# A change to a kernel

A Trainium2 kernel in raw Bass for eight cores. Each change is traced through the code before it is run; then its result is given, and at the end why.

## The inputs

From the reference program:

~~~python
kernel_name = 'mk_seq_postln_d1_jaxref_4096_dffe32'
def setup_inputs(seed: int = 0):
    np.random.seed(seed)
    _w = jnp.asarray
    def _L0_attn_setup():
        import jax, jax.numpy as jnp
        import numpy as np
        EMB_DIM = 4096
        N_HEADS = 32
        QKV_DIM = EMB_DIM // N_HEADS
        B, S = (4, 4096)
        key = jax.random.key(seed)
        ks = jax.random.split(key, 7)
        std = 1.0 / np.sqrt(EMB_DIM)
        x = jax.random.normal(ks[0], (B, S, EMB_DIM), dtype=jnp.float32)
        Wq = jax.random.normal(ks[1], (EMB_DIM, QKV_DIM, N_HEADS), dtype=jnp.float32) * std
        bq = jnp.zeros((QKV_DIM, N_HEADS), dtype=jnp.float32)
        Wk = jax.random.normal(ks[2], (EMB_DIM, QKV_DIM, 1), dtype=jnp.float32) * std
        bk = jnp.zeros((QKV_DIM, 1), dtype=jnp.float32)
        Wv = jax.random.normal(ks[3], (EMB_DIM, QKV_DIM, 1), dtype=jnp.float32) * std
        bv = jnp.zeros((QKV_DIM, 1), dtype=jnp.float32)
        return {'x': x, 'Wq': Wq, 'bq': bq, 'Wk': Wk, 'bk': bk, 'Wv': Wv, 'bv': bv}
    _L0_attn_in = _L0_attn_setup()
    def _L0_ffn_setup():
        import jax, jax.numpy as jnp
        import numpy as np
        SCALING = 32.0 / 16.0
        key = jax.random.key(seed)
        ks = jax.random.split(key, 7)
        B, T, D, O, R, E = (4, 2048, 4096, 4096, 16, 8)
        x = jax.random.normal(ks[0], (B, T, D), dtype=jnp.float32)
        base_W = jax.random.normal(ks[1], (O, D), dtype=jnp.float32) * D ** (-0.5)
        base_b = jax.random.normal(ks[2], (O,), dtype=jnp.float32) * 0.01
        router_W = jax.random.normal(ks[3], (2 * E - 1, D), dtype=jnp.float32) * D ** (-0.5)
        router_b = jax.random.normal(ks[4], (2 * E - 1,), dtype=jnp.float32) * 0.01
        A = jax.random.normal(ks[5], (E, R, D), dtype=jnp.float32) * D ** (-0.5)
        Bm = jax.random.normal(ks[6], (E, O, R), dtype=jnp.float32) * R ** (-0.5)
        assigned_idx = 0
        others = [i for i in range(E) if i != assigned_idx]
        expert_map = jnp.array([assigned_idx] * E + others, dtype=jnp.int32)
        return {'x': x, 'base_W': base_W, 'base_b': base_b, 'router_W': router_W, 'router_b': router_b, 'A': A, 'B': Bm, 'expert_map': expert_map}
    _L0_ffn_in = _L0_ffn_setup()
    _d = {
        "L0_attn_x": _L0_attn_in["x"],
        "L0_attn_Wq": _L0_attn_in["Wq"],
        "L0_attn_bq": _L0_attn_in["bq"],
        "L0_attn_Wk": _L0_attn_in["Wk"],
        "L0_attn_bk": _L0_attn_in["bk"],
        "L0_attn_Wv": _L0_attn_in["Wv"],
        "L0_attn_bv": _L0_attn_in["bv"],
        "L0_ffn_base_W": _L0_ffn_in["base_W"],
        "L0_ffn_base_b": _L0_ffn_in["base_b"],
        "L0_ffn_router_W": _L0_ffn_in["router_W"],
        "L0_ffn_router_b": _L0_ffn_in["router_b"],
        "L0_ffn_A": _L0_ffn_in["A"],
        "L0_ffn_B": _L0_ffn_in["B"],
        "L0_ffn_expert_map": _L0_ffn_in["expert_map"],
    }
    _x0 = _d["L0_attn_x"]
    _d["L0_attn_x"] = jax.random.normal(jax.random.fold_in(jax.random.key(seed), 1), (2, 8192, 4096), dtype=_x0.dtype)
    del _x0
    return _d
~~~

## The kernel

This version passes the check below. Parts that the changes do not touch are left out, as marked.

~~~python
from contextlib import ExitStack
import numpy as np
import ml_dtypes
import concourse.bass as bass
import concourse.mybir as mybir
from concourse.bass_utils import run_bass_kernel_spmd
F32 = mybir.dt.float32
BF16 = mybir.dt.bfloat16
I32 = mybir.dt.int32
AF = mybir.ActivationFunctionType
ALU = mybir.AluOpType
AX = mybir.AxisListType
NT = 2048
T = 16
NCH = 32
D = 4096
NHS = 16
HW = 256
SCALE_Q = 1.0 / float(np.sqrt(128.0))
EPS = 1e-5
NQP = 64
QC = 129
KO = NCH * QC
AHEAD = 7
SUMMED = 11
# ... lines 26 to 34 left out
    def inc(self, instr, amount=1):
        instr.then_inc(self.h, amount)
        self.n += amount
        return self.n
# ... lines 39 to 75 left out
        has = [t for t in left[h] if s0 >= 8 * (t + 1) + 6]
# ... lines 77 to 117 left out
SLOT = {h: h % 2 for h in range(14)}
SLOT[14], SLOT[15] = 2, 0
# ... lines 120 to 129 left out
W_TILE = {h: (done_step(FINAL[h - 2]) + 2) // 8 + 1 for h in (9, 10, 11, 12)}
assert max(W_TILE.values()) < T, W_TILE
SUM_AT = {9: W_TILE[9] + 1, 10: W_TILE[10] + 1}
# ... lines 133 to 143 left out
def build_program():
# ... lines 145 to 147 left out
    xt_d = dram("xt", [T, 128, D])
# ... lines 149 to 163 left out
    eye = np.eye(128, dtype=np.float32)
# ... lines 165 to 175 left out
    with st:
        st.enter_context(nc.allow_low_precision(reason="sums in float32, rounded once as stored"))
        mk = lambda name: Sem(nc, st, name)
# ... lines 179 to 181 left out
        def place(at, *what):
            for name, n, dt in what:
                sz = n * (2 if dt is BF16 else 4)
                mem[name] = nc.alloc_sbuf_tensor_at(name, [128, n], dt, offset=at)
                at += (sz + 31) // 32 * 32
            assert at <= top, (what[-1][0], at, top)
            return at
        at = place(base0, ("xT", T * D, BF16))
        wat = at
        at = place(at, ("w0", NCH * HW, BF16), ("w1", NCH * HW, BF16))
        at = place(at, ("wr", SUMMED * HW, BF16), ("std", T, F32), ("ep2", T, F32),
                   ("p2", 2048, BF16))
        place(at - 4096, ("bqs", 32, F32))
        place(at - 4096, ("bn2", T * 54, F32), ("mv2", 2 * T, F32), ("ln2", T, F32),
              ("rs2", T, F32), ("nmn", T, F32), ("nm2", T, F32))
        regQ = at
        at = place(regQ, ("qk", T * 256, BF16))
        place(regQ, *[(f"wqs{i}", 2048, BF16) for i in range(4)])
        regT = at
        at = place(regT + 8192, ("wqk", NCH * 258, BF16), ("wv", NCH * 128, BF16),
                   ("biasqk", 256, F32))
        regV = at
        at = place(regV, ("vT", NT, BF16))
        place(at, *[(f"za{i}", HW, BF16) for i in range(NZA)])
# ... lines 206 to 212 stand in the diff
                   ("qm0", 128, BF16), ("qm1", 128, BF16), ("nm", 128, BF16),
                   ("nmsw", 128, BF16), ("tq0", 128, BF16), ("tq1", 128, BF16))
        after_attention = b1
# ... lines 216 to 221 stand in the diff
        assert b1 <= regV, (b1, regV)
        place(at, ("sr0", 512, BF16), ("sr1", 256, BF16), ("var1", T, F32), ("lnv", T, F32),
              ("rst", T, F32))
        place(at + 2048, ("idm", 128, BF16), ("idf", 128, F32),
              ("sel", 6, F32), ("sxn", T, F32), ("epsc", 1, F32), ("bvc", 1, F32),
              ("bqc", 1, F32), ("kmx", 1, F32), ("kmn", 1, F32))
        c1 = place(regT, ("btb", D, BF16), ("bb8", D, BF16))
        regC = c1
        c1 = place(regC, ("arw", NCH * 143, BF16))
        c1 = place(c1, ("ars0", 143, F32), ("ars1", 143, F32), ("ars2", 143, F32))
        assert c1 <= after_attention, (c1, after_attention)
        c2 = place(regV, ("rbb", 15, F32), ("iota", 120, BF16), ("emi", 15, I32), ("emf", 15, F32),
# ... lines 234 to 239 left out
        place(regC, ("w2", NCH * HW, BF16))
        f1 = regC + NCH * HW * 2
        place(f1, ("tm0", 512, F32), ("tm1", 512, F32), *[(f"yo{i}", 512, F32) for i in range(3)])
        w2at = regC
        w12n = (w2at - (wat + NCH * HW * 2)) // 2 + NCH * HW
        w12h = nc.alloc_sbuf_tensor_at("w12", [128, w12n], BF16, offset=wat + NCH * HW * 2)
        m = {k: v.ap() for k, v in mem.items()}
        rows = [nc.alloc_sbuf_tensor_at(f"row{t}", [128, D], BF16,
                                        offset=base0 + row_home(t) * D * 2).ap() for t in range(T)]
        y8 = [nc.alloc_sbuf_tensor_at(f"y8_{q}", [128, 512], F32,
                                      offset=base0 + 6 * D * 2 + q * 2048).ap() for q in range(8)]
        pS = [st.enter_context(nc.psum_tensor(f"pS{i}", [128, 1024], F32)).ap() for i in range(2)]
        pN = st.enter_context(nc.psum_tensor("pN", [128, 512], F32)).ap()
# ... lines 253 to 255 left out
        pV = [pN, pM]
        xT = m["xT"].rearrange("p (t c n) -> p t c n", t=T, c=NCH)
        W = [m[f"w{i}"].rearrange("p (c n) -> p c n", c=NCH) for i in range(3)]
# ... lines 259 to 263 left out
        qk = m["qk"].rearrange("p (t n) -> p t n", t=T)
        bn2 = m["bn2"].rearrange("p (t n) -> p t n", t=T)
        vT, WRt, idm, idf = m["vT"], m["wr"], m["idm"], m["idf"]
        QE = [m["qe0"], m["qe1"]]
        PB = [m["p0"], m["p1"], m["p2"]]
        KM = [[m["km00"], m["km01"]], [m["km10"], m["km11"]]]
        QM = [m["qm0"], m["qm1"]]
        low_, high_ = m["sel"][:, 0:1], m["sel"][:, 1:2]
        m4_ = [m["sel"][:, 2 + j:3 + j] for j in range(4)]
        def oT(t):
            return qk[:, t, 0:128]
        def hwT(t):
            return qk[:, t, 128:256]
        def slab(h, lo, hi):
            if h in (13, 14):
                return bass.AP(w12h, (h - 13) * (w12n - NCH * HW) + lo * HW,
                               [[w12n, 128], [HW, hi - lo], [1, HW]])
            return W[SLOT[h]][:, lo:hi, :]
        def w12(c):
            return bass.AP(w12h, c * HW, [[w12n, 128], [w12n - NCH * HW, 2], [1, HW]])
# ... lines 284 to 290 stand in the diff
        s_wr = mk("s_wr")
        s_eye = mk("s_eye")
        s_g = mk("s_g"); s_ge = mk("s_ge"); s_gd = mk("s_gd"); s_ga = mk("s_ga")
        s_bd = mk("s_bd")
        r_z = Ring(nc, st, "s_z", 4)
        r_za = Ring(nc, st, "s_za", NZA)
        s_q = mk("s_q"); s_qe = mk("s_qe"); s_vq = mk("s_vq"); s_ve = mk("s_ve")
# ... lines 298 to 303 stand in the diff
        s_ar = mk("s_ar"); s_bt = mk("s_bt"); s_c3 = mk("s_c3"); s_b8 = mk("s_b8")
        s_nmx = mk("s_nmx"); s_er = mk("s_er"); s_hw = mk("s_hw"); s_ht = mk("s_ht")
        s_hte = mk("s_hte")
        s_u = mk("s_u"); s_vv = mk("s_vv"); s_ue = mk("s_ue"); s_vve = mk("s_vve")
        s_c = mk("s_c"); s_ct = mk("s_ct"); s_ca = mk("s_ca")
        s_row = [[mk(f"s_row{t}_{i}") for i in range(2)] for t in range(6)]
        s_mv = mk("s_mv"); s_l2 = mk("s_l2"); s_r2 = mk("s_r2"); s_n2 = mk("s_n2")
        s_y = mk("s_y"); s_yv = mk("s_yv"); r_y = Ring(nc, st, "s_yd", 3); r_y8 = Ring(nc, st, "s_y8", 8)
        def w_landed(eng, h, j):
            eng.wait_ge(s_w[SLOT[h]][j].h, 16 * (TURN[h] + 1))
# ... lines 314 to 322 left out
        with nc.Block() as blk:
            @blk.gpsimd
            def _(g):
                def load_w(h):
                    s = SLOT[h]
                    if h >= 2 and h != 14:
# ... lines 329 to 347 stand in the diff
                            s_wv.inc(g.dma_start(wv[:, cs, :], wv_d[:, cs, :]), 16)
                for half in range(2):
                    cs = slice(16 * half, 16 * half + 16)
                    at_k = KO + 2048 * half
                    s_kv.inc(g.dma_start(m["wqk"][:, at_k:at_k + 2048],
                                         wk_d[:, cs, :].rearrange("p c n -> p (c n)")), 16)
# ... lines 354 to 365 left out
                def km(a):
                    if a >= 2:
                        g.wait_ge(s_s.h, 8 * (a - 1))
                    k_ = qk[:, a, 128:256]
                    s_km.inc(g.tensor_scalar(out=KM[a % 2][0], in0=k_, scalar1=low_, scalar2=high_,
                                             op0=ALU.mult, op1=ALU.add))
                    s_km.inc(g.tensor_scalar(out=KM[a % 2][1], in0=k_, scalar1=high_, scalar2=low_,
                                             op0=ALU.mult, op1=ALU.add))
# ... lines 374 to 387 left out
                def vm(H):
                    a, hf = H // 2, H % 2
                    if H >= 2:
                        g.wait_ge(s_nd.h, 4 * (H - 1))
                    dst = bass.AP(mem[f"vm{H % 2}"], 0, [[512, 128], [132, 4], [32, 4], [1, 4]])
# ... lines 393 to 398 stand in the diff
                    for h in W_TILE:
# ... lines 400 to 406 stand in the diff
                for half in range(2):
                    cs = slice(16 * half, 16 * half + 16)
                    s_ar.inc(g.dma_start(arw[:, cs, :], ar_d[:, cs, :]), 16)
                s_bt.inc(g.dma_start(m["btb"], bt_d), 16)
                s_b8.inc(g.dma_start(m["bb8"], bb_d.unsqueeze(0).to_broadcast([128, D])), 16)
# ... lines 412 to 416 left out
                for i in range(NJ * T):
# ... lines 418 to 424 left out
                    s_ca.inc(g.tensor_tensor(piece, m[f"tm{i % 2}"], piece, ALU.add))
            @blk.sync
            def _(sy):
                s_idm.inc(sy.dma_start(idm, id_h.ap()), 16)
                def store_z(k):
# ... lines 430 to 432 left out
                    ring.issue(sy, z_d[t * 128:t * 128 + 128, h * HW:h * HW + HW], m[zo])
                for k in range(NA):
                    store_z(k)
                    if k == 0:
                        s_bv.inc(sy.dma_start(m["bvc"], bv_d.unsqueeze(1)), 16)
# ... lines 438 to 496 left out
                    r_y8.landed(sy, i)
            @blk.tensor
            def _(te):
                def mm(k, c):
                    kind, h, t, o = JOBS[k]
# ... lines 502 to 516 stand in the diff
                        if c == 2 * h:
                            te.wait_ge(s_eye.h, h + 1)
                    if kind == "ar":
                        ins = te.matmul(out[:, 0:143], xT[:, t, c, :], arw[:, c, :],
                                        start=(c == 0), stop=(c == NCH - 1))
                        if c == NCH - 1:
                            s_g.inc(ins)
                        return
                    ins = te.matmul(out[:, 0:HW], xT[:, t, c, :], W[SLOT[h]][:, c, :],
# ... lines 526 to 528 left out
                    if kind == "d":
# ... lines 530 to 532 left out
                        ins = te.matmul(out[:, 0:HW], hwT(t), m["btb"][:, h * HW:h * HW + HW],
                                        start=False, stop=True)
                    s_g.inc(ins)
                def values(gq):
                    bank = pN if gq % 2 == 0 else pM
# ... lines 538 to 541 left out
                    for c in range(NCH):
                        ins = te.matmul(bank.rearrange("p (t n) -> p t n", t=4), wv[:, c, :],
                                        xT[:, 4 * gq:4 * gq + 4, c, :],
                                        start=(c == 0), stop=(c == NCH - 1))
                    s_vq.inc(ins)
                for k in range(NA):
# ... lines 548 to 551 left out
                    if k == NA - 12:
# ... lines 553 to 555 left out
                        s_bqp.inc(te.matmul(pN[:, 0:128], m["biasqk"][:, 0:128], idf,
# ... lines 557 to 560 left out
                for t in range(T):
                    if t >= 2:
                        te.wait_ge(s_qe.h, t - 1)
                    for c in range(NCH):
                        ins = te.matmul(pS[t % 2][:, 0:2 * QC].rearrange("p (j n) -> p j n", j=2),
                                        xT[:, t, c, :], wqk(c),
                                        start=(c == 0), stop=(c == NCH - 1))
                    s_q.inc(ins)
                def scores(n):
                    a, hf, s = n // 8, (n // 4) % 2, n % 4
                    if s == 0:
                        te.wait_ge(s_km.h, 2 * a + 2)
                        te.wait_ge(s_qx.h, 2 * a + hf + 1)
# ... lines 574 to 577 left out
                    for g in range(4):
                        r = slice(32 * g, 32 * g + 32)
                        ins = te.matmul(pC[g], KM[a % 2][hf][r, :],
                                        QE[hf][r, s * 512:s * 512 + 512], start=True, stop=True)
                    s_s.inc(ins)
                def reduce_p(n):
                    H, s = n // 4, n % 4
                    te.wait_ge(s_ex.h, 2 * n + 2)
                    if s == 0:
                        te.wait_ge(s_vm.h, H + 1)
                        if H == 0:
# ... lines 589 to 595 stand in the diff
                                        PB[n % 3][:, g * 512:g * 512 + 512],
                                        start=(s == 0), stop=(s == 3))
                    s_nd.inc(ins)
                def turn_e(H):
                    te.wait_ge(s_xt.h, H + 1)
                    if H == 0:
                        te.wait_ge(s_id.h, 32)
                        te.wait_ge(s_ve.h, 4)
                    elif H % 2 == 0:
                        te.wait_ge(s_ot.h, H // 2)
                    elif H >= 3:
                        te.wait_ge(s_vs.h, H // 2)
                    else:
                        te.wait_ge(s_dv.h, 1)
                    s_tr.inc(te.transpose(pM[:, 0:128], m[f"e{H % 2}"], idf))
                def mean_o(a):
                    te.wait_ge(s_dv.h, 2 * a + 2)
                    te.wait_ge(s_sx.h, a + 1)
                    te.matmul(pM[:, 0:128], m["onef"], m[f"ou{a % 2}"], start=True, stop=False)
                    s_mn.inc(te.matmul(pM[:, 0:128], m["sxb"], idf, start=False, stop=True))
# ... lines 616 to 622 left out
                def turn_h(t):
# ... lines 624 to 626 left out
                    else:
                        te.wait_ge(s_vs.h, T)
                    s_ht.inc(te.matmul(pM[:, 0:128], m[f"hb{t % 2}"], idm, start=True, stop=True))
                k, c = NA, 0
                for n in range(NSTEP):
                    a, i = n // 8, n % 8
                    scores(n)
                    if n >= 2 and n % 2 == 0:
                        reduce_p(n - 2)
                        reduce_p(n - 1)
                    for x in range(gemm_mms(n)):
                        mm(k, c)
# ... lines 639 to 651 stand in the diff
                reduce_p(NSTEP - 2)
                reduce_p(NSTEP - 1)
                for k in range(NB, NJOB):
                    kind, h, t, o = JOBS[k]
                    for c in range(NCH):
                        mm(k, c)
                        if k == NB and c == 8:
                            var_x(T - 2, 2 * T - 1)
                        if k == NB and c == 28:
                            turn_e(2 * T - 1)
# ... lines 662 to 670 left out
                def unit_u(t):
# ... lines 672 to 677 left out
                    for c in range(NCH):
                        if t == 0:
                            if c % 8 == 0:
                                w_landed(te, 13, c // 8)
                                w_landed(te, 14, c // 8)
                            if c == 26:
                                te.wait_ge(s_eye.h, 14)
                            if c == 28:
                                te.wait_ge(s_eye.h, 15)
# ... lines 687 to 692 left out
                def unit_v(t):
                    out = pV[t % 2][:, 0:HW]
                    if t == 0:
                        te.wait_ge(s_xt.h, 2 * T)
# ... lines 697 to 700 left out
                    for c in range(NCH):
                        if t == 0:
                            if c % 8 == 0:
                                w_landed(te, 15, c // 8)
                            if c == 30:
                                te.wait_ge(s_eye.h, 16)
                        te.matmul(out, xT[:, t, c, :], W[0][:, c, :], start=(c == 0), stop=False)
                        if t >= 2 and c in SLOTS_V:
                            slot(t, len(SLOTS_U) + SLOTS_V.index(c))
                    s_vv.inc(te.matmul(out, hwT(t), m["btb"][:, 15 * HW:16 * HW],
                                       start=False, stop=True))
                def corr(i):
# ... lines 713 to 721 left out
                    for x0, x1, fix in parts:
                        here = bank[:, x0 * HW:x1 * HW]
                        cols = slice(j * 512 + x0 * HW, j * 512 + x1 * HW)
                        ins = te.matmul(here, hwT(t), m["btb"][:, cols], start=True, stop=not fix)
                        if fix:
                            ins = te.matmul(here, oT(t), WRt[:, cols], start=False, stop=True)
                    s_c.inc(ins)
                def slot(t, q):
# ... lines 730 to 736 stand in the diff
                unit_v(1)
                for t in range(2, T):
                    unit_u(t)
                    unit_v(t)
            @blk.scalar
            def _(sc):
                def evict_z(k):
# ... lines 744 to 756 left out
                    s_ge.inc(sc.activation(zo, pF[k % 2][:, 0:HW], AF.Copy))
                def evict_v(gq):
# ... lines 759 to 761 left out
                    bank = pN if gq % 2 == 0 else pM
# ... lines 763 to 775 left out
                def deviation(a):
                    sc.wait_ge(s_vs.h, a + 1)
# ... lines 778 to 843 left out
            def _(v):
                def put(ins):
                    s_v.inc(ins)
                def own():
                    v.wait_ge(s_v.h, s_v.n)
                def eye(h):
                    w_landed(v, h, (2 * h) // 8)
                    if h == 0:
                        v.wait_ge(s_idm.h, 16)
                    if h in (13, 14):
                        at_ = bass.AP(w12h, (h - 13) * (w12n - NCH * HW) + 2 * h * HW,
                                      [[w12n, 128], [HW + 128, 2], [1, 128]])
                    else:
                        at_ = bass.AP(mem[f"w{SLOT[h]}"], 2 * h * HW,
                                      [[NCH * HW, 128], [HW + 128, 2], [1, 128]])
                    s_eye.inc(v.tensor_tensor(at_, at_, idm.unsqueeze(1).to_broadcast([128, 2, 128]),
                                              ALU.add))
                def sum_w(h, j):
                    if j == 0:
                        v.wait_ge(s_eye.h, h + 1)
                        for q in range(4):
# ... lines 865 to 870 stand in the diff
                eye(1)
                for h in range(2):
                    for j in range(4):
                        sum_w(h, j)
                for i in range(NQP):
                    for h in W_BEFORE:
                        if W_BEFORE[h] == i:
                            eye(h)
                    c, half = i // 2, i % 2
                    r_wq.landed(v, i)
                    src = m[f"wqs{i % 4}"].rearrange("p (d h) -> p d h", h=32)
                    at_q = QC * c + 64 * half
                    s_wqr.inc(v.reduce_sum(m["wqk"][:, at_q:at_q + 64], src, axis=AX.X))
                    if i == 24:
                        v.wait_ge(s_bq.h, 16)
                        put(v.reduce_sum(m["bqc"], m["bqs"], axis=AX.X))
                        own()
                        s_bqr.inc(v.tensor_copy(m["biasqk"][:, 0:128],
                                                m["bqc"].to_broadcast([128, 128])))
                    for h in W_BEFORE:
                        if i - W_BEFORE[h] in (0, 3, 6, 9):
                            sum_w(h, (i - W_BEFORE[h]) // 3)
                swap = [(x + 16) % 32 for x in range(32)]
                def prep(a):
                    q_, k_ = qk[:, a, 0:128], qk[:, a, 128:256]
                    put(v.tensor_reduce(m["kmx"], k_, axis=AX.X, op=ALU.max, negate=True))
                    put(v.tensor_reduce(m["kmn"], k_, axis=AX.X, op=ALU.min, negate=True))
                    own()
                    put(v.tensor_scalar(out=m["t1q"], in0=q_, scalar1=m["kmx"], scalar2=None,
                                        op0=ALU.mult))
                    own()
                    put(v.scalar_tensor_tensor(m["nm"], q_, m["kmn"], m["t1q"], ALU.mult, ALU.min))
                    own()
                    put(v.stream_shuffle(m["nmsw"], m["nm"], swap))
                    own()
                    put(v.tensor_scalar(out=m["tq0"], in0=m["nmsw"], scalar1=high_, scalar2=None,
                                        op0=ALU.mult))
                    put(v.tensor_scalar(out=m["tq1"], in0=m["nmsw"], scalar1=low_, scalar2=None,
                                        op0=ALU.mult))
# ... lines 910 to 917 stand in the diff
                        v.wait_ge(s_s.h, 8 * (a - 1) + 4 * hf + 4)
                    s_qx.inc(v.tensor_tensor(
                        QE[hf].rearrange("p (j d) -> p j d", j=16),
                        QM[hf].unsqueeze(1).to_broadcast([128, 16, 128]),
                        m["dmask" if a else "dmask0"].rearrange("p (j d) -> p j d", j=16),
                        ALU.mult))
                v.wait_ge(s_bqp.h, 1)
                put(v.tensor_copy(m["biasqk"][:, 0:128], pN[:, 0:128]))
                own()
# ... lines 927 to 929 left out
                for t in range(T):
                    v.wait_ge(s_q.h, t + 1)
                    put(v.tensor_scalar(out=m["sxn"][:, t:t + 1], in0=pS[t % 2][:, 128:129],
                                        scalar1=-1.0 / D, scalar2=None, op0=ALU.mult))
                    both = pS[t % 2][:, 0:2 * QC].rearrange("p (j n) -> p j n", j=2)
                    s_qe.inc(v.tensor_tensor(qk[:, t, :].rearrange("p (j n) -> p j n", j=2),
                                             both[:, :, 0:128],
                                             m["biasqk"].rearrange("p (j n) -> p j n", j=2),
                                             ALU.add))
                    if t == 2:
                        eye(7)
                    if t == 10:
                        eye(8)
                    if t in (3, 5, 7, 9):
                        sum_w(7, (t - 3) // 2)
                    if t in (11, 13):
                        sum_w(8, (t - 11) // 2)
                    if t == 12:
                        v.wait_ge(s_qe.h, T - 3)
                        v.wait_ge(s_ve.h, 4)
                        v.wait_ge(s_c2.h, 16)
                        prep(0)
                    if t >= 14:
                        expand(0, t - 14)
                v.wait_ge(s_qe.h, T)
# ... lines 955 to 972 stand in the diff
                    both = pM[:, 0:128].rearrange("p (g c) -> p g c", g=4)
                    rc = m["rc"].rearrange("p (g c) -> p g c", g=4)
                    put(v.reciprocal(rc, both[:, :, 16:32]))
# ... lines 976 to 986 stand in the diff
                def fold(a):
                    v.wait_ge(s_ot.h, a + 1)
                    v.wait_ge(s_g.h, RAWEND[a] + 1)
                    s_fold.inc(v.tensor_tensor(xT[:, a, :, :], xT[:, a, :, :],
                                               oT(a).unsqueeze(1).to_broadcast([128, NCH, 128]),
                                               ALU.add))
                def squares(a):
                    v.wait_ge(s_fold.h, a + 1)
                    if a >= 1:
                        v.wait_ge(s_vs.h, a)
                    sq, half = m["sq"], m["sr0"]
                    for i in range(2):
                        src = xT[:, a, 16 * i:16 * i + 16, :]
                        own()
                        put(v.tensor_tensor(sq.rearrange("p (c n) -> p c n", c=16), src, src,
                                            ALU.mult))
                        own()
                        put(v.tensor_tensor(sq[:, 0:1024], sq[:, 0:1024], sq[:, 1024:2048],
                                            ALU.add))
                        own()
                        if i == 0:
                            put(v.tensor_tensor(half, sq[:, 0:512], sq[:, 512:1024], ALU.add))
                        else:
                            put(v.tensor_tensor(sq[:, 0:512], sq[:, 0:512], sq[:, 512:1024],
                                                ALU.add))
                    own()
                    put(v.tensor_tensor(half, half, sq[:, 0:512], ALU.add))
                    own()
                    if a >= 1:
                        v.wait_ge(s_vr.h, a)
                    s_sq.inc(v.tensor_tensor(m["sr1"], half[:, 0:256], half[:, 256:512], ALU.add))
                    v.wait_ge(s_sq.h, a + 1)
# ... lines 1019 to 1042 stand in the diff
                    div(2 * a)
# ... lines 1044 to 1053 stand in the diff
                    if a == 0:
                        sum_w(8, 2)
                        sum_w(8, 3)
                def gate_a(t):
                    k = next(x for x in BY_AR if JOBS[x][2] == t)
                    v.wait_ge(s_g.h, k + 1)
# ... lines 1060 to 1065 left out
                    put(v.scalar_tensor_tensor(m[f"lg{t % 2}"], ars[:, 128:143],
                                               m["rst"][:, t:t + 1], m["rbb"], ALU.mult, ALU.add))
                    own()
                    s_nmx.inc(v.reduce_max(m[f"nmx{t % 2}"], m[f"lg{t % 2}"], axis=AX.X,
                                           negate=True))
                def gate_b(t):
                    ars, er = m[f"ars{t % 3}"], m[f"er{t % 2}"]
                    v.wait_ge(s_er.h, t + 1)
                    own()
                    if t >= 1:
                        v.wait_ge(s_hw.h, t)
                    put(v.reciprocal(m["rcp"], m[f"sme{t % 2}"]))
                    put(v.max(m["m8"], er))
                    own()
                    put(v.match_replace(m["rest"], m["m8"], er, 0.0))
                    own()
                    put(v.tensor_tensor(m["ps"], er, m["rest"], ALU.subtract))
                    own()
                    put(v.tensor_tensor(m["w8x"].rearrange("p (e n) -> p e n", e=8),
                                        m["oh"].rearrange("p (e n) -> p e n", e=8),
                                        m["ps"].unsqueeze(1).to_broadcast([128, 8, 15]),
                                        ALU.mult))
                    own()
                    put(v.reduce_sum(m["w8"], m["w8x"].rearrange("p (e n) -> p e n", e=8),
                                     axis=AX.X))
# ... lines 1091 to 1097 left out
                def evict_d(k):
# ... lines 1099 to 1105 left out
                    s_gd.inc(v.scalar_tensor_tensor(zo, m["bb8"][:, h * HW:h * HW + HW],
                                                    m["std"][:, t:t + 1], pF[k % 2][:, 0:HW],
                                                    ALU.mult, ALU.add))
# ... lines 1109 to 1117 left out
                put(v.tensor_copy(m["emf"], m["emi"]))
                own()
                put(v.tensor_tensor(m["oh"].rearrange("p (e n) -> p e n", e=8),
                                    m["iota"].rearrange("p (e n) -> p e n", e=8),
                                    m["emf"].unsqueeze(1).to_broadcast([128, 8, 15]),
                                    ALU.is_equal))
                own()
                put(v.tensor_scalar(out=m["oh"], in0=m["oh"], scalar1=2.0, scalar2=None,
                                    op0=ALU.mult))
                held = None
                for k in range(NB, NJOB):
# ... lines 1129 to 1131 left out
                        if held is not None:
                            gate_b(held)
                        held = t
                        if t == T - 1:
                            gate_b(t)
                    elif kind == "d":
# ... lines 1138 to 1143 stand in the diff
                    own()
                    s_mv.inc(v.bn_aggr(m["mv2"][:, 2 * t:2 * t + 2], bn2[:, t, :]))
                    v.wait_ge(s_mv.h, 2 * t + 1)
                    s_mv.inc(v.tensor_scalar(out=m["nmn"][:, t:t + 1], in0=m["mv2"][:, 2 * t:2 * t + 1],
                                             scalar1=-1.0, scalar2=None, op0=ALU.mult))
                def corr_a(i):
# ... lines 1150 to 1153 left out
                    s_ct.inc(v.scalar_tensor_tensor(m[f"tm{i % 2}"], m["bb8"][:, j * 512:j * 512 + 512],
                                                    m["std"][:, t:t + 1], pC[i % 4],
                                                    ALU.mult, ALU.add))
                def corr_b(i):
                    t, j = i // NJ, i % NJ
                    v.wait_ge(s_ca.h, i + 1)
                    put(v.bn_stats(bn2[:, t, 6 * j:6 * j + 6], rows[t][:, j * 512:j * 512 + 512]))
                def end_u(t):
                    v.wait_ge(s_u.h, t + 1)
                    dst = rows[t][:, 13 * HW:15 * HW]
                    s_ue.inc(v.scalar_tensor_tensor(dst, m["bb8"][:, 13 * HW:15 * HW],
                                                    m["std"][:, t:t + 1], pF[t % 2],
                                                    ALU.mult, ALU.add))
                    v.wait_ge(s_ue.h, t + 1)
                    put(v.bn_stats(bn2[:, t, 42:48], dst))
                def end_v(t):
                    v.wait_ge(s_vv.h, t + 1)
                    dst = rows[t][:, 15 * HW:16 * HW]
                    s_vve.inc(v.scalar_tensor_tensor(dst, m["bb8"][:, 15 * HW:16 * HW],
                                                     m["std"][:, t:t + 1], pV[t % 2][:, 0:HW],
                                                     ALU.mult, ALU.add))
# ... lines 1175 to 1262 left out
~~~

## The check

Each version is built for the chip and then run in the instruction-level simulator with its race detector on. The run must end, and the outputs must be finite and agree with the reference within bounds. A version can fail by a data race, a semaphore race, a deadlock, NaN or inf, wrong values, a read of memory that it has not written, or a refusal by the build. The simulator fills memory that was never written with NaN and refuses most reads of bytes that still belong to an earlier tile.

## Change 1, to the kernel above

~~~diff
--- before.py
+++ after.py
@@ -206,7 +206,9 @@
         at = place(at, *[(f"zo{i}", HW, BF16) for i in range(4)])
         b1 = place(regT, ("qe0", 2048, BF16), ("qe1", 2048, BF16), ("p0", 2048, BF16),
                    ("p1", 2048, BF16), ("dmask", 2048, BF16), ("vm0", 512, BF16),
-                   ("vm1", 512, BF16), ("e0", 128, F32), ("ou0", 128, F32))
+                   ("vm1", 512, BF16), ("e0", 128, F32), ("ou0", 128, F32),
+                   ("t1p", 128, F32), ("t2p", 128, F32))
+        place(b1 - 1024, ("ql", 128, BF16), ("qh", 128, BF16))
         wvat = regT + 8192 + NCH * 258 * 2
         assert b1 <= wvat
         b1 = place(wvat, *[(f"km{i}{x}", 128, BF16) for i in range(2) for x in range(2)],
@@ -216,6 +218,7 @@
         place(b1, ("t1q", 128, F32))
         b1 = place(b1, ("e1", 128, F32), ("ou1", 128, F32), ("rc", 64, F32))
         place(b1, ("dmask0", 2048, BF16))
+        place(b1, ("x4", 512, F32))
         b1 = place(b1, ("sq", 2048, BF16))
         assert b1 <= wvat + NCH * 128 * 2
         b1 = place(b1, ("onef", 128, F32), ("oneb", 128, BF16), ("sxb", 128, F32))
@@ -284,7 +287,7 @@
         s_id = mk("s_id"); s_idm = mk("s_idm"); s_bq = mk("s_bq"); s_bqr = mk("s_bqr"); s_bqp = mk("s_bqp")
         s_bqk = mk("s_bqk"); s_bv = mk("s_bv"); s_kv = mk("s_kv"); s_wv = mk("s_wv"); s_one = mk("s_one")
         s_x = [mk(f"s_x{t}") for t in range(T)]
-        s_x0 = [mk(f"s_x0_{j}") for j in range(4)]
+        s_x0 = [mk(f"s_x0_{j}") for j in range(2)]
         s_w = [[mk(f"s_w{i}_{j}") for j in range(4)] for i in range(3)]
         r_wq = Ring(nc, st, "s_wq", 4)
         s_wqr = mk("s_wqr")
@@ -298,6 +301,8 @@
         s_c2 = mk("s_c2"); s_pz = mk("s_pz")
         s_km = mk("s_km"); s_vm = mk("s_vm"); s_qx = mk("s_qx"); s_s = mk("s_s")
         s_ex = mk("s_ex"); s_nd = mk("s_nd"); s_xt = mk("s_xt"); s_tr = mk("s_tr")
+        s_xp = mk("s_xp"); s_kx = mk("s_kx"); s_nm = mk("s_nm"); s_sh = mk("s_sh"); s_qm = mk("s_qm")
+        s_pp = mk("s_pp")
         s_dv = mk("s_dv"); s_mn = mk("s_mn"); s_sx = mk("s_sx"); s_ot = mk("s_ot"); s_fold = mk("s_fold")
         s_sq = mk("s_sq"); s_vr = mk("s_vr"); s_vs = mk("s_vs"); s_lnv = mk("s_lnv")
         s_std = mk("s_std"); s_v = mk("s_v")
@@ -329,19 +334,24 @@
                         before = [x for x in range(h) if SLOT[x] == s][-1]
                         g.wait_ge(s_g.h, FINAL[before] + 1)
                         if before < SUMMED:
-                            g.wait_ge(s_wr.h, 4 * (before + 1))
+                            g.wait_ge(s_wr.h, 8 * (before + 1))
                     for j in range(4):
                         s_w[s][j].inc(g.dma_start(slab(h, 8 * j, 8 * j + 8),
                                                   wt_d[h, :, 8 * j:8 * j + 8, :]), 16)
                 for j in range(4):
-                    s_x0[j].inc(g.dma_start(xT[:, 0, 8 * j:8 * j + 8, :],
-                                            xt_d[0, :, 1024 * j:1024 * j + 1024]), 16)
+                    if j % 2 == 0:
+                        s_x0[j // 2].inc(g.dma_start(xT[:, 0, 8 * j:8 * j + 16, :],
+                                                     xt_d[0, :, 1024 * j:1024 * j + 2048]), 16)
                     s_w[0][j].inc(g.dma_start(W[0][:, 8 * j:8 * j + 8, :],
                                               wt_d[0, :, 8 * j:8 * j + 8, :]), 16)
-                s_x[1].inc(g.dma_start(xT[:, 1, :, :], xt_d[1]), 16)
+                def load_x(t):
+                    for i in range(2):
+                        s_x[t].inc(g.dma_start(xT[:, t, 16 * i:16 * i + 16, :],
+                                               xt_d[t, :, 2048 * i:2048 * i + 2048]), 16)
+                load_x(1)
                 load_w(1)
                 for t in range(2, T):
-                    s_x[t].inc(g.dma_start(xT[:, t, :, :], xt_d[t]), 16)
+                    load_x(t)
                     if t == 3:
                         for half in range(2):
                             cs = slice(16 * half, 16 * half + 16)
@@ -393,6 +403,38 @@
                     src = vT[:, a * 128:a * 128 + 128].rearrange(
                         "p (g f s j) -> p f s g j", g=4, f=2, s=4)[:, hf]
                     s_vm.inc(g.tensor_copy(dst, src))
+                def shift(a):
+                    q_ = qk[:, a, 0:128]
+                    g.wait_ge(s_kx.h, 2 * a)
+                    if a >= 2:
+                        g.wait_ge(s_sh.h, a - 1)
+                        g.wait_ge(s_qm.h, 2 * (a - 1))
+                    s_pp.inc(g.tensor_scalar(out=m["t1p"], in0=q_, scalar1=m["kmx"], scalar2=None,
+                                             op0=ALU.mult))
+                    s_pp.inc(g.tensor_scalar(out=m["t2p"], in0=q_, scalar1=m["kmn"], scalar2=None,
+                                             op0=ALU.mult))
+                    g.wait_ge(s_pp.h, s_pp.n)
+                    s_nm.inc(g.tensor_tensor(m["nm"], m["t1p"], m["t2p"], ALU.min))
+                def merge(a):
+                    q_ = qk[:, a, 0:128]
+                    g.wait_ge(s_nm.h, a)
+                    s_pp.inc(g.tensor_scalar(out=m["ql"], in0=q_, scalar1=low_, scalar2=None,
+                                             op0=ALU.mult))
+                    s_pp.inc(g.tensor_scalar(out=m["qh"], in0=q_, scalar1=high_, scalar2=None,
+                                             op0=ALU.mult))
+                    g.wait_ge(s_sh.h, a)
+                    s_pp.inc(g.tensor_scalar(out=m["tq0"], in0=m["nmsw"], scalar1=high_, scalar2=None,
+                                             op0=ALU.mult))
+                    s_pp.inc(g.tensor_scalar(out=m["tq1"], in0=m["nmsw"], scalar1=low_, scalar2=None,
+                                             op0=ALU.mult))
+                    g.wait_ge(s_pp.h, s_pp.n)
+                    g.wait_ge(s_qx.h, 2 * a)
+                    s_qm.inc(g.tensor_tensor(QM[0], m["ql"], m["tq0"], ALU.add))
+                    s_qm.inc(g.tensor_tensor(QM[1], m["qh"], m["tq1"], ALU.add))
+                def spread_sx(a):
+                    if a >= 1:
+                        g.wait_ge(s_mn.h, a)
+                    s_sx.inc(g.tensor_copy(m["sxb"], m["sxn"][:, a:a + 1].to_broadcast([128, 128])))
                 vm(0)
                 vm(1)
                 for a in range(T):
@@ -400,7 +442,11 @@
                         if W_TILE[h] == a:
                             load_w(h)
                     if a + 1 < T:
+                        shift(a + 1)
+                        merge(a + 1)
                         km(a + 1)
+                    spread_sx(a)
+                    if a + 1 < T:
                         vm(2 * a + 2)
                         vm(2 * a + 3)
                 g.wait_ge(s_nd.h, NSTEP)
@@ -502,15 +548,15 @@
                     out = pF[k % 2]
                     if c == 0:
                         if k < 32 and t > 0:
-                            te.wait_ge(s_x[t].h, 16)
+                            te.wait_ge(s_x[t].h, 32)
                         if k >= 2:
                             evicted(te, k - 2)
                         if o:
                             te.wait_ge(s_fold.h, t + 1)
                         if kind == "ar" and t == 0:
                             te.wait_ge(s_ar.h, 32)
-                    if k == 0 and c % 8 == 0:
-                        te.wait_ge(s_x0[c // 8].h, 16)
+                    if k == 0 and c % 16 == 0:
+                        te.wait_ge(s_x0[c // 16].h, 16)
                     if h is not None and k == FIRST[h]:
                         if c % 8 == 0:
                             w_landed(te, h, c // 8)
@@ -589,7 +635,7 @@
                             te.wait_ge(s_pz.h, 6)
                             te.wait_ge(s_ve.h, 4)
                         else:
-                            te.wait_ge(s_xt.h, H)
+                            te.wait_ge(s_xp.h, H)
                     for g in range(4):
                         b = (s * 4 + g) * 32
                         ins = te.matmul(pN[32 * g:32 * g + 32, :], m[f"vm{H % 2}"][:, b:b + 32],
@@ -639,13 +685,14 @@
                         c += 1
                         if c == NCH:
                             k, c = k + 1, 0
-                        if x == 9:
+                        if x == 16:
                             if i == 1 and a >= 1:
                                 turn_e(2 * a - 1)
+                            if i == 5:
+                                turn_e(2 * a)
+                        if x == 9:
                             if i == 2 and a >= 1:
                                 mean_o(a - 1)
-                            if i == 5:
-                                turn_e(2 * a)
                             if i == 0 and a >= 2:
                                 var_x(a - 2, 2 * a - 1)
                 assert k == NB and c == 0
@@ -730,7 +777,7 @@
                     todo = corr_jobs(t)
                     if q < len(todo):
                         corr(todo[q])
-                te.wait_ge(s_wr.h, 4 * SUMMED)
+                te.wait_ge(s_wr.h, 8 * SUMMED)
                 unit_u(0)
                 unit_u(1)
                 unit_v(0)
@@ -865,6 +912,14 @@
                             w_landed(v, h, q)
                     src = W[SLOT[h]][:, :, 64 * j:64 * j + 64].rearrange("p c n -> p n c")
                     s_wr.inc(v.reduce_sum(WRt[:, h * HW + 64 * j:h * HW + 64 * j + 64], src,
+                                          axis=AX.X), 2)
+                def sum_eighth(h, j):
+                    if j == 0:
+                        v.wait_ge(s_eye.h, h + 1)
+                        for q in range(4):
+                            w_landed(v, h, q)
+                    src = W[SLOT[h]][:, :, 32 * j:32 * j + 32].rearrange("p c n -> p n c")
+                    s_wr.inc(v.reduce_sum(WRt[:, h * HW + 32 * j:h * HW + 32 * j + 32], src,
                                           axis=AX.X))
                 v.memset(m["epsc"], EPS)
                 eye(0)
@@ -910,8 +965,20 @@
                     own()
                     put(v.scalar_tensor_tensor(QM[0], q_, low_, m["tq0"], ALU.mult, ALU.add))
                     put(v.scalar_tensor_tensor(QM[1], q_, high_, m["tq1"], ALU.mult, ALU.add))
+                def bounds(a):
+                    k_ = qk[:, a, 128:256]
+                    s_kx.inc(v.tensor_reduce(m["kmx"], k_, axis=AX.X, op=ALU.max, negate=True))
+                    s_kx.inc(v.tensor_reduce(m["kmn"], k_, axis=AX.X, op=ALU.min, negate=True))
+                def swap_rows(a):
+                    v.wait_ge(s_nm.h, a)
+                    if a == 1:
+                        own()
+                    s_sh.inc(v.stream_shuffle(m["nmsw"], m["nm"], swap))
                 def expand(a, hf):
-                    own()
+                    if a == 0:
+                        own()
+                    else:
+                        v.wait_ge(s_qm.h, 2 * (a - 1) + 1 + hf)
                     if a == 1 and hf == 0:
                         v.wait_ge(s_c2.h, 32)
                     if a >= 1:
@@ -955,18 +1022,15 @@
                 for i in range(NA - NZA, NA):
                     r_za.landed(v, i)
                 def extract(H):
-                    e = m[f"e{H % 2}"]
                     v.wait_ge(s_nd.h, 4 * H + 4)
-                    put(v.tensor_scalar(out=e, in0=pN[:, 0:128], scalar1=m4_[0], scalar2=None,
-                                        op0=ALU.mult))
-                    for j in range(1, 4):
-                        own()
-                        ins = v.scalar_tensor_tensor(e, pN[:, j * 128:j * 128 + 128], m4_[j], e,
-                                                     ALU.mult, ALU.add)
-                        if j < 3:
-                            put(ins)
-                        else:
-                            s_xt.inc(ins)
+                    own()
+                    s_xp.inc(v.tensor_tensor(m["x4"].rearrange("p (d j) -> p j d", j=4),
+                                             pN.rearrange("p (j d) -> p j d", j=4),
+                                             m["sel"][:, 2:6].unsqueeze(2).to_broadcast([128, 4, 128]),
+                                             ALU.mult))
+                    v.wait_ge(s_xp.h, H + 1)
+                    s_xt.inc(v.reduce_sum(m[f"e{H % 2}"],
+                                          m["x4"].rearrange("p (d j) -> p d j", j=4), axis=AX.X))
                 def div(H):
                     a, hf = H // 2, H % 2
                     v.wait_ge(s_tr.h, H + 1)
@@ -976,11 +1040,6 @@
                     own()
                     ou = m[f"ou{a % 2}"].rearrange("p (g f c) -> p f g c", g=4, f=2)[:, hf]
                     s_dv.inc(v.tensor_tensor(ou, both[:, :, 0:16], rc, ALU.mult))
-                    if hf == 0:
-                        if a >= 1:
-                            v.wait_ge(s_mn.h, a)
-                        s_sx.inc(v.tensor_copy(m["sxb"],
-                                               m["sxn"][:, a:a + 1].to_broadcast([128, 128])))
                 def finish_o(a):
                     v.wait_ge(s_mn.h, a + 1)
                     s_ot.inc(v.tensor_tensor(oT(a), m[f"ou{a % 2}"], pM[:, 0:128], ALU.add))
@@ -1019,24 +1078,27 @@
                 def variance(a):
                     v.wait_ge(s_vr.h, a + 1)
                     s_vs.inc(v.tensor_copy(m["var1"][:, a:a + 1], pM[:, 0:1]))
-                    v.wait_ge(s_vs.h, a + 1)
-                    put(v.tensor_scalar(out=m["ep2"][:, a:a + 1], in0=m["var1"][:, a:a + 1],
-                                        scalar1=EPS / D, scalar2=EPS * EPS, op0=ALU.mult,
-                                        op1=ALU.add))
                 for a in range(T):
                     if a >= 1:
                         extract(2 * a - 1)
+                    if a + 1 < T:
+                        bounds(a + 1)
+                    if a >= 1:
+                        expand(a, 1)
                     if a >= 2:
                         variance(a - 2)
                     if a >= 1:
-                        expand(a, 1)
-                    if a >= 1:
                         div(2 * a - 1)
                     if a + 1 < T:
-                        prep(a + 1)
+                        swap_rows(a + 1)
                     if a >= 1:
                         finish_o(a - 1)
                         fold(a - 1)
+                    for h in SUM_AT:
+                        if SUM_AT[h] <= a < SUM_AT[h] + 4:
+                            if a == SUM_AT[h]:
+                                eye(h)
+                            sum_eighth(h, 2 * (a - SUM_AT[h]))
                     extract(2 * a)
                     if a + 1 < T:
                         expand(a + 1, 0)
@@ -1044,10 +1106,8 @@
                     if a >= 1:
                         squares(a - 1)
                     for h in SUM_AT:
-                        if a == SUM_AT[h]:
-                            eye(h)
                         if SUM_AT[h] <= a < SUM_AT[h] + 4:
-                            sum_w(h, a - SUM_AT[h])
+                            sum_eighth(h, 2 * (a - SUM_AT[h]) + 1)
                     for h in (11, 12):
                         if a == min(W_TILE[h] + 1, T - 1):
                             eye(h)
@@ -1138,6 +1198,9 @@
                         evict_d(k)
                     if k == NB + 5:
                         variance(T - 1)
+                        v.wait_ge(s_vs.h, T)
+                        put(v.tensor_scalar(out=m["ep2"], in0=m["var1"], scalar1=EPS / D,
+                                            scalar2=EPS * EPS, op0=ALU.mult, op1=ALU.add))
                     if kind == "d" and t == 9:
                         eye(13)
                 def norm(t):
~~~

### Trace

1. The hunks in order.
- SBUF map: `t1p`, `t2p` after `ou0`; `ql`, `qh` at `b1 - 1024`; `x4` at the start of `dmask0`/`sq`.
- `s_x0` goes from four semaphores to two; six are added (`s_xp`, `s_kx`, `s_nm`, `s_sh`, `s_qm`, `s_pp`).
- `load_w` waits `s_wr` at 8 per head; tile 0 arrives in two DMAs, other tiles through `load_x` in two.
- GpSimd gains `shift`, `merge`, `spread_sx`.
- TensorE: `s_x` 32, `s_x0[c // 16]`, `s_xp` in `reduce_p`, `turn_e` at `x == 16`, `s_wr` 8 per head.
- VectorE: `sum_w` increments by 2, `sum_eighth` by 1; `bounds`, `swap_rows`, a new `expand` wait, a two-instruction `extract`; the `sxb` copy leaves `div`, `ep2` moves to `k == NB + 5`, the tile loop is reordered.

2. Space. From regT: five tiles of 4096 = 20480, `vm0`+`vm1` 2048 = 22528, `e0`+`ou0` 1024 = 23552, `t1p`+`t2p` 1024 = 24576. `wvat` is regT + 8192 + 16512 = regT + 24704, so `assert b1 <= wvat` holds with 128 bytes over. `x4` is 2048 bytes inside the 4096 of `sq`, and `b1` is not moved by it.

3. Do `ql` and `qh` damage `t1p`? They are its two 256-byte halves. `merge(a)` begins with `g.wait_ge(s_nm.h, a)`, so the `min` that reads `t1p` is complete. The next `shift(a)` writes `t1p` after `s_qm >= 2 * (a - 1)`, when both adds of each earlier merge have read `ql`/`qh`. Closed. The bytes were once the tail of `wqk`: `shift(1)` waits `s_kx >= 2`, from `bounds(1)`, behind `v.wait_ge(s_qe.h, T)`, so all projection matmuls are done. `arw` later covers them, after `g.wait_ge(s_nd.h, NSTEP)`, which follows score matmuls behind `s_qx` and hence `s_qm`.

4. Input counts. Tile 0: j = 0 loads chunks 0..15 from columns 0..2047, j = 2 chunks 16..31 from 2048..4095. TensorE waits index 0 at c = 0 and index 1 at c = 16. Other tiles add 16 twice and wait for 32, which requires both halves. Closed.

5. GpSimd counts. `s_kx` is 2, 4, .., 30 after bounds 1, 2, .., 15, and `shift(a)` waits 2a. `s_qm` is 2a after merge a; `expand(a, 0)` waits 2a - 1 and `expand(a, 1)` waits 2a. `s_pp` waits for everything issued so far. Each new semaphore has one incrementing engine.
Overwrites: `kmx` by `bounds(a + 1)` follows `expand(a, 0)`, whose `s_qm` wait puts it after `shift(a)`. `nm` in `shift(a)` waits `s_sh >= a - 1`. `nmsw` in `swap_rows(a + 1)` follows `expand(a, 1)`, hence the `tq` reads. `QM` in `merge(a)` waits `s_qx >= 2a`. For a = 1 the old readers in `prep(0)` were drained by `own()` in `expand(0, ..)`. Closed.

6. Is q still intact when GpSimd reads it? `finish_o(a)` overwrites `qk[:, a, 0:128]` in tile a + 1, after `expand(a, 1)` waited `s_qm >= 2a`. The q reads precede those adds. Operands are all SBUF, as the Trainium skill's PSUM page demands for GpSimd.

7. `spread_sx` reads `sxn`, whose writes themselves increment `s_v`. The last column is written at t = 15, then `expand(0, 1)` calls `own()`, then `bounds(1)` raises `s_kx`, which GpSimd has waited for. Overwriting `sxb` waits `s_mn >= a`. `mean_o(a)` waits `s_sx >= a + 1`, given in GpSimd tile a, one tile ahead. Closed.

8. `extract`. `x4[d*4+j] = pN[j*128+d] * m4_j`, then a sum over j: the old value. One PSUM input, one SBUF input. `reduce_p` at s = 0 waits `s_xp >= H`, so H reads of `pN` are complete. `dmask0`: `reduce_p(3)` follows `scores(4)`, which waited `s_qx >= 2`, so both tile-0 expands are finished. `sq` after `x4`: `div(2a)` waits `s_tr`, which follows `s_xt`. `x4` after `sq`: `own()` opens `extract`. The next `x4` write follows an intervening `div`. Closed.

9. Deadlock. For tile a: TensorE at 8a needs `km(a)` and `expand(a, 0)`, both from round a - 1. It finishes H = 2a - 1, so `extract(2a-1)`, `bounds(a+1)`, `expand(a, 1)` run; GpSimd then does `shift(a+1)`. `div(2a-1)` needs `turn_e` at i = 1, which needs no fold of this tile. `swap_rows(a+1)` and `merge(a+1)` follow. At a = 0 there is only `bounds(1)`, then `swap_rows(1)`; at a = 15 none is called. No cycle here.

10. `x == 16` needs at least 17 matmuls in the i = 1 and i = 5 steps. `gemm_mms` is left out. Heads 0..6 must end before the attention, because `eye(7)` is issued in the projection phase; if heads 7..11 fill it, 80 jobs × 32 / 128 steps is 20 per step. That is an estimate with room, not a proof.

11. A new coupling: `load_w` now precedes `shift(a+1)`, for which VectorE waits. `load_w(11)` wants `s_wr >= 80`, and head 9's sums run in tiles `W_TILE[9]+1` to `+4`. Also, where heads 9 and 10 overlap in a tile, `(10, 0)` comes before `(9, 7)`, so 80 can be reached one eighth early. Harmless only if `W_TILE[11]` is at least `W_TILE[9] + 6`, since then GpSimd has waited on an `s_sh` issued after `(9, 7)`; `+ 4` would be a cycle, `+ 5` a possible race. At 20 per step heads 7, 8, 9 end near steps 25, 51, 77, giving tiles 4, 7, 10: a gap of 6. Head 10's sums end in tile 11, before head 12 near tile 14. The left-out scheduling lines decide this.

12. Totals: a head gives 4 × 2 or 8 × 1 = 8, eleven heads 88 = `8 * SUMMED`. The increment of 2 departs from the Trainium skill's overview, which gives 1 for compute semaphores; `Sem.inc` passes any amount to `then_inc`, and whether the builder objects is not printed.

13. `ep2` is now computed after `s_vs >= T`. Its readers are left out. Formerly it carried only `s_v`, with no cross-engine signal of its own, and its natural use is the final norm, where `own()` before `bn_aggr` covers it. `turn_e` at `x == 16` keeps its `pM` waits and its place between `var_x`, `mean_o` and the scores.

14. Weighing: no printed line shows a certain fault. Ranked doubts are the `s_wr` interleaving (11), the step length (10) and the increment of 2 (12). The riskiest new access is `x4` over `sq`, closed by the `s_tr` wait in `div` and the `own()` in `extract`. The forecast is a pass.

Verdict before the run: it passes the check (chance of passing: 75 in 100).

### Result

The version was refused by the build.

~~~text
AssertionError: tensor_tensor on nc.gpsimd: min with in0 dt.float32, in1 dt.float32 and out dt.bfloat16 has no Pool-engine datapath: with a floating-point out the Pool engine runs only pow, or add, subtract and mult on floating-point inputs (neuron-cc: NCC_IBIR766 "the Pool engine only supports pow/add/subtract/mult for float TensorTensor", or NCC_IXCG966 / NCC_IXCG083 when in0 is a 32- or 64-bit integer); use nc.vector.tensor_tensor
  line 1316, in kernel: nc = build_program()
  line 329, in build_program: @blk.gpsimd
  line 445, in _: shift(a + 1)
  line 417, in shift: s_nm.inc(g.tensor_tensor(m["nm"], m["t1p"], m["t2p"], ALU.min))
~~~

## Trying a fix

The build stops at `s_nm.inc(g.tensor_tensor(m["nm"], m["t1p"], m["t2p"], ALU.min))` in the new `shift`, reached from `shift(a + 1)` in the GpSimd block. `t1p` and `t2p` are float32 and `nm` is bfloat16; with a floating-point output a `tensor_tensor` on the Pool engine takes only pow, or add, subtract and mult on floating-point inputs. The trace ordered this access but never asked whether the engine has `min`. The products before it and the adds in `merge` use allowed operations, and no other printed GpSimd instruction asks for `min`. This repair puts the minimum on VectorE and keeps both products on GpSimd. `swap_rows` is the place: it waited for that result and is its only reader. VectorE then has to wait for the products. `s_pp` gains 2 in `shift` and 4 in `merge`, so before round a's merge it stands at 6(a - 1) + 2 = 6a - 4.

~~~diff
--- before.py
+++ after.py
@@ -414,6 +414,4 @@
                     s_pp.inc(g.tensor_scalar(out=m["t2p"], in0=q_, scalar1=m["kmn"], scalar2=None,
                                              op0=ALU.mult))
-                    g.wait_ge(s_pp.h, s_pp.n)
-                    s_nm.inc(g.tensor_tensor(m["nm"], m["t1p"], m["t2p"], ALU.min))
                 def merge(a):
                     q_ = qk[:, a, 0:128]
@@ -971,7 +969,9 @@
                     s_kx.inc(v.tensor_reduce(m["kmn"], k_, axis=AX.X, op=ALU.min, negate=True))
                 def swap_rows(a):
-                    v.wait_ge(s_nm.h, a)
+                    v.wait_ge(s_pp.h, 6 * a - 4)
                     if a == 1:
                         own()
+                    s_nm.inc(v.tensor_tensor(m["nm"], m["t1p"], m["t2p"], ALU.min))
+                    v.wait_ge(s_nm.h, a)
                     s_sh.inc(v.stream_shuffle(m["nmsw"], m["nm"], swap))
                 def expand(a, hf):
~~~

VectorE supports this minimum. `merge(a)` still waits `s_nm >= a`, so `ql` and `qh` overwrite `t1p` only after it is read, and the next `s_pp` increments come after the VectorE wait. The next `shift` follows that merge, which protects `t2p` as well. The wait chain keeps its order, so no cycle is added. The build stopped before the VectorE block, so the increment of 2, the strided `x4` write and the left-out schedule remain the larger risks. Chance of passing: 70 in 100.

The patched version passed the check.

The run confirms that the version passes once the minimum is issued on VectorE behind `s_pp >= 6a - 4`; the increment of 2 and the left-out schedule passed along with it, and it was not run on a chip. The patch cures the fault. It gives up GpSimd's share of the minimum, which now stands in VectorE's queue between `div` and the shuffle. `scalar_tensor_tensor`, the form in `prep`, could also take the place of the second product.

## Why change 1 failed

The deciding rule comes from the message: an elementwise operation with two tensor inputs and a floating-point output has a limited list of ops on the Pool engine, and a minimum is not on it. It is a question of which engine can execute the op, so no semaphore count or ordering plays any part. Before the change `prep` computed every tile's minimum on `nc.vector`, inside `scalar_tensor_tensor`, which kept these lines outside the rule.

On a chip. The build refuses this version, so no program exists and nothing reaches a chip.

The trace in hindsight. Step 6 stopped short. What it states is true, but it passed the GpSimd operands with "Operands are all SBUF", testing only their memory, and step 5 treated `nm` only as a matter of waits. No step set `ALU.min` against what the engine can execute. Step 14's "no printed line shows a certain fault" was therefore false, and so was its forecast. The printed code showed a warning: every other compute op that the change gives GpSimd is a multiply, an add or a copy, and the passing `prep` kept its min on `nc.vector`.

Step 12's doubt is answered by the patched version, which leaves the increment of 2 in place and builds. The lines of steps 10 and 11 are likewise left in place, and the simulator found nothing in either. Step 10 gave a wrong reason, though: `load_w(7)` waits for head 5, the head before it in its slot, so `eye(7)` shows only that heads 0..5 have ended. It is `eye(8)`, at `t == 10`, whose load waits for head 6. Step 3's argument still holds there: `merge(a)` waits `s_nm >= a`, now raised by VectorE once the minimum has read `t1p`, and `shift(1)` still waits on `s_kx` before its first write over the old `wqk` bytes.

To carry over. When a change moves a `tensor_tensor` from VectorE to GpSimd, check its ALU op and dtypes as well as its operands' memory: the message allows a floating-point output only pow, or add, subtract and mult on floating-point inputs, so a min with a floating-point output stays on VectorE.
